# A change to a kernel

A Trainium2 kernel in raw Bass. Each change is traced through the code before it is run; then its result is given, and at the end why.

## The inputs

The reference program's inputs, by name, type and shape:

~~~text
x: float32 [4096, 512]
adj: float32 [4096, 4096]
L0_gnn_Wq: float32 [512, 512]
L0_gnn_bq: float32 [512]
L0_gnn_Wk: float32 [512, 512]
L0_gnn_bk: float32 [512]
L0_gnn_Wv: float32 [512, 512]
L0_gnn_bv: float32 [512]
L1_gnn_W: float32 [8, 512, 64]
L1_gnn_b: float32 [8, 64]
L1_gnn_a_self: float32 [8, 64]
L1_gnn_a_neigh: float32 [8, 64]
~~~

## The kernel

This version passes the check below. Parts that the changes do not touch are left out, as marked.

~~~python
from contextlib import ExitStack
import concourse.bass as bass
from concourse import mybir
ALU = mybir.AluOpType
ACT = mybir.ActivationFunctionType
AX = mybir.AxisListType
F32 = mybir.dt.float32
F16 = mybir.dt.float16
U32 = mybir.dt.uint32
P = 128
LN2 = 0.6931471805599453
def adj_resnorm_kernel(nc, x, adj, wq, bq, wk, wv, bv, w1, b1, a_self, a_neigh, out):
    N, D = x.shape
    H, _, DH = w1.shape
    NT = N // P
    KC = D // P
    CH = 512
    NCH = N // CH
    JB = CH // P
    NG = NT // JB
    NQ = 4
    QW = N // NQ
    SLOTS = 3
    assert D == 512 and N % CH == 0 and H * DH == D and NT % 3 == 2 and NG % 2 == 0
    W_UP = 32.0
    XT_UP = 0.125
    Y_UP = 8.0
    XV_UP = 32.0
    X1_UP = 8.0
    B_UP = 16.0
    P_LOG2 = 14
    HALF_SCALE = 0.5 / float(D) ** 0.5
    NEG_INF = -1.0e10
    EPS = 1.0e-5
    ctx = ExitStack()
    with ctx:
        def sb(name, shape, dt):
            return ctx.enter_context(nc.sbuf_tensor(name, shape, dt))
        def sem(name):
            return ctx.enter_context(nc.semaphore(name))
        def dram(name, shape, dt):
            return nc.dram_tensor(name, shape, dt, kind="Internal").ap()
        xT = sb("xT", [P, 2, KC, N], F16)
        xv = sb("xv", [P, 2, NT, D], F16)
        ring = sb("ring", [P, SLOTS, N], F32)
# ... lines 46 to 48 left out
        eT = sb("eT", [P, QW], F32)
# ... lines 50 to 85 left out
        pT = ring[:, :, :].bitcast(F16).rearrange("p s (q a n) -> p s q a n", q=NQ, a=2)
# ... lines 87 to 90 left out
        w16 = ring[:, 2, :].bitcast(F16).rearrange("p (w a c n) -> p w a c n", w=2, a=2, c=KC)
        ybuf = ring[:, 2, N // 2:N].bitcast(F16).rearrange("p (j a c n) -> p j a c n", j=JB, a=2, c=KC)
        wvf = xv[:, 0, 24:32, :].bitcast(F32).rearrange("p (c b) n -> p c (b n)", c=KC)
        w1f = xv[:, 1, 24:32, :].bitcast(F32).rearrange("p (c b) n -> p c (b n)", c=KC)
        prod = [xv[:, a, 16:24, :].bitcast(F32).rearrange("p (c b) n -> p c (b n)", c=KC) for a in range(2)]
        ab = [eT[:, s * D:(s + 1) * D] for s in range(2)]
        yf = [res, post]
        usq = top2[:, :, :].rearrange("p t k -> p (t k)")[:, 0:KC * 2 * H]
        brf = yq[:, :, :, :].bitcast(F32).rearrange("p a c n -> p (a c n)")
        brh = postT[:, 0, :, :].rearrange("p c n -> p (c n)")
        brl = postT[:, 1, :, :].rearrange("p c n -> p (c n)")
        S = [ctx.enter_context(nc.psum_tensor(f"S{k}", [P, CH], F32)) for k in range(3)]
        PT = [ctx.enter_context(nc.psum_tensor(f"PT{k}", [P, CH], F32)) for k in range(2)]
        O = ctx.enter_context(nc.psum_tensor("O", [P, CH], F32))
        T = ctx.enter_context(nc.psum_tensor("T", [P, CH], F32))
        VF = ctx.enter_context(nc.psum_tensor("VF", [P, CH], F32))
        SC = [S[0], S[1], S[2], PT[0]]
        y_d = dram("y_scratch", [N, 2 * KC * P], F16)
        x1_d = dram("x1_scratch", [N, D], F32)
        f_d = dram("feats_scratch", [N, D], F32)
        wqk_in = [sem(f"wqk_in{o}") for o in range(KC)]
        bq_in, bq_hi, bq_lo, csum_set = map(sem, ("bq_in", "bq_hi", "bq_lo", "csum_set"))
        wv_in, w1_in, small_in, a_in = map(sem, ("wv_in", "w1_in", "small_in", "a_in"))
        xs_in = [sem("xs_in0"), sem("xs_in1")]
        const_set, brf_zero = sem("const_set"), sem("brf_zero")
        sel_set = sem("sel_set")
        ident_zero, ident_set = sem("ident_zero"), sem("ident_set")
        w_hi, w_lo = sem("w_hi"), sem("w_lo")
        m_ready, m_hi, m_lo = sem("m_ready"), sem("m_hi"), sem("m_lo")
# ... lines 120 to 122 left out
        br_hi, br_lo, br_set = sem("br_hi"), sem("br_lo"), sem("br_set")
        prod_set, u_set, usq_set, usum_ready, thr_set = map(sem, ("prod_set", "u_set", "usq_set", "usum_ready", "thr_set"))
        onesq_set = sem("onesq_set")
        xt_ready, xt_hi, xt_lo = sem("xt_ready"), sem("xt_hi"), sem("xt_lo")
        yp_ready, y_f, y_hi, y_lo = sem("yp_ready"), sem("y_f"), sem("y_hi"), sem("y_lo")
        xv_hi, xv_lo = sem("xv_hi"), sem("xv_lo")
        y_out = sem("y_out")
        adj_in = sem("adj_in")
        y_in, res_in, x1_out, f_out = map(sem, ("y_in", "res_in", "x1_out", "f_out"))
        s_ready, s_used = sem("s_ready"), sem("s_used")
        rmax_set, shift_set = sem("rmax_set"), sem("shift_set")
        p_ready, rsum_set, rinv_set = sem("p_ready"), sem("rsum_set"), sem("rinv_set")
        pt_ready, pt_hi, pt_lo, pv_done = map(sem, ("pt_ready", "pt_hi", "pt_lo", "pv_done"))
        ctx_set, ctxT_ready, ctxT_hi, ctxT_lo = map(sem, ("ctx_set", "ctxT_ready", "ctxT_hi", "ctxT_lo"))
        v_ready, h_set, stats_set, mv_set, ve_set, rstd_set = map(
            sem, ("v_ready", "h_set", "stats_set", "mv_set", "ve_set", "rstd_set"))
        x1_set, x1T_ready, x1T_hi, x1T_lo = map(sem, ("x1_set", "x1T_ready", "x1T_hi", "x1T_lo"))
        f_ready, f_set = sem("f_ready"), sem("f_set")
        cand_set, cidx_set = sem("cand_set"), sem("cidx_set")
        top_set, gidx_set, pickf_set, scan_set = map(sem, ("top_set", "gidx_set", "pickf_set", "scan_set"))
        ok_chain, count_ready, flag_set = sem("ok_chain"), sem("count_ready"), sem("flag_set")
        NE = NT // JB
        x1r_in = [sem(f"x1r_in{e}") for e in range(NE)]
        got_in = [sem(f"got_in{e}") for e in range(NE)]
        e_sum, e_stats, e_mv, e_sd, e_chain, e_rstd, e_out, out_done = map(
# ... lines 148 to 158 left out
        onesq = x1r[:, NT - JB, 0:P]
# ... lines 160 to 174 left out
        def if_general(eng, path, from_one=()):
            eng.wait_ge(flag_set, 1)
            with eng.register("proven") as proven:
                eng.reg_load(proven, flag[0:1, 0:1])
                with eng.If_ne(proven, N):
                    eng.wait_ge(out_done, 16 * NE)
                    for semaphore in from_one:
                        eng.sem_inc(semaphore, 1)
                    path()
        block = ctx.enter_context(nc.Block())
        def run_steps(eng, step, rounds, first=2):
            for s in range(first):
                step(s, s)
            with eng.Fori(0, rounds) as i:
                for k in range(3):
                    step(i * 3 + (first + k), first + k)
            for s in range(first + 3 * rounds, NT + 2):
                step(s, s)
# ... lines 193 to 212 left out
        def _(sp):
# ... lines 214 to 218 left out
            def load_x(g, k):
                sp.dma_start(xs[k % 2], x[bass.ds(g * (JB * P), JB * P), :]
                             .rearrange("(j p) n -> p j n", p=P)).then_inc(xs_in[k % 2], 16)
# ... lines 222 to 231 left out
            for kc in range(KC):
                sp.dma_start(w1f[:, kc, :].rearrange("p (h d) -> p h d", h=H),
                             w1[:, kc * P:(kc + 1) * P, :].rearrange("h p d -> p h d")).then_inc(w1_in, 16)
            sp.wait_ge(m_ready, KC)
            load_x(1, 1)
            def store_queries(g):
                sp.wait_ge(y_lo, (g + 1) * KC)
                sp.dma_start(y_d[bass.ds(g * (JB * P), JB * P), :].rearrange("(j p) m -> p j m", p=P),
                             ybuf.rearrange("p j a c n -> p j (a c n)")).then_inc(y_out, 16)
            def group(g, k):
                sp.wait_ge(xt_ready, (g + 1) * KC)
                sp.wait_ge(xv_hi, g + 1)
                sp.wait_ge(xv_lo, g + 1)
                load_x(g + 2, k)
                store_queries(g)
# ... lines 247 to 264 left out
            sp.wait_ge(adj_in, 16)
            sp.dma_start(ring[:, 1, :], adj[P:2 * P, :]).then_inc(adj_in, 16)
            def step(s, c):
                if 1 <= c < NT - 1:
                    if c >= 2:
                        sp.wait_ge(pv_done, s - 1)
                    sp.wait_ge(adj_in, s * 16 + 16)
                    sp.dma_start(ring[:, (c + 1) % SLOTS, :], adj[bass.ds((s + 1) * P, P), :]
                                 ).then_inc(adj_in, 16)
                if c >= 2:
                    sp.wait_ge(x1_set, s - 1)
                    sp.dma_start(x1_d[bass.ds((s - 2) * P, P), :], res[:, :]).then_inc(x1_out, 16)
                if c < NT - 1 and c != 1:
                    sp.wait_ge(s_ready, (s + 1) * NCH)
                    sp.dma_start(yq_flat, y_d[bass.ds((s + 1 + (c == 0)) * P, P), :]).then_inc(y_in, 16)
                if 1 <= c <= NT:
                    if c >= 2:
                        sp.wait_ge(x1_out, (s - 1) * 16)
                        sp.wait_ge(x1T_ready, s - 1)
                    else:
                        sp.wait_ge(y_lo, KC * NG)
                    sp.dma_start(res[:, :], x[bass.ds((s - 1) * P, P), :]).then_inc(res_in, 16)
                if c >= 2:
                    sp.wait_ge(f_set, s - 1)
                    sp.dma_start(f_d[bass.ds((s - 2) * P, P), :], post[:, :]).then_inc(f_out, 16)
                if c == NT:
                    sp.wait_ge(s_ready, NT * NCH)
                    for e in range(NE - 1):
                        load_x1(e)
            def load_x1(e):
                sp.dma_start(x1r[:, e * JB:(e + 1) * JB, :],
                             x1_d[e * JB * P:(e + 1) * JB * P, :].rearrange("(j p) n -> p j n", p=P)
                             ).then_inc(x1r_in[e], 16)
# ... lines 298 to 331 left out
        def _(pool):
            pool.memset(brf[:, :], 0.0).then_inc(brf_zero, 1)
            pool.memset(ident[:, :], 0.0).then_inc(ident_zero, 1)
            pool.wait_ge(ident_zero, 1)
            pool.affine_select(out=ident[:, :], in_=ident[:, :], compare_op=ALU.not_equal, fill=1.0,
                               base=0, pattern=[[-1, P]], channel_multiplier=1).then_inc(ident_set, 1)
            pool.memset(ones[:, :], 1.0)
            pool.memset(eps[:, :], EPS)
            pool.memset(mhalf[:, :], -0.5)
            for q in range(NQ):
                last = pool.memset(offs[:, q, :], float(q * QW))
            last.then_inc(const_set, 1)
            pool.wait_ge(w1_in, 16 * KC)
            pool.wait_ge(a_in, 32)
            for k in range(2):
                for kc in range(KC):
                    pool.tensor_tensor(prod[k][:, kc, :], w1f[:, kc, :], ab[k], ALU.mult).then_inc(prod_set, 1)
            def step(s, c):
                if c >= 2:
                    pool.wait_ge(mv_set, s - 1)
                    pool.tensor_tensor(ve[:, :], mv[:, 1:2], eps[:, :], ALU.add).then_inc(ve_set, 1)
                    pool.wait_ge(ve_set, s - 1)
                    pool.tensor_tensor(rstd[:, :], ve[:, :], mhalf[:, :], ALU.pow).then_inc(rstd_set, 1)
            with pool.Fori(2, NT + 1) as s:
                step(s, 2)
            pool.wait_ge(s_ready, NT * NCH)
            pool.memset(onesq, 1.0).then_inc(onesq_set, 1)
            step(NT + 1, NT + 1)
            pool.wait_ge(f_out, 16 * NT)
            pool.wait_ge(scan_set, 2 * NT)
            for t in range(NT):
                pool.indirect_dma_start(out=got[:, t, :], out_offset=None, in_=f_d,
                                        in_offset=bass.IndirectOffsetOnAxis(ap=pick[:, t:t + 1], axis=0)
                                        ).then_inc(got_in[t // JB], 16)
            def general():
                with pool.Fori(0, NT) as t:
                    pool.wait_ge(gh_mv, t + 1)
                    pool.tensor_tensor(ve[:, :], mv[:, 1:2], eps[:, :], ALU.add).then_inc(gh_ve, 1)
                    pool.wait_ge(gh_ve, t + 1)
                    pool.tensor_tensor(rstd[:, :], ve[:, :], mhalf[:, :], ALU.pow).then_inc(gh_rstd, 1)
            if_general(pool, general)
        @block.tensor
        def _(pe):
            Y = [S[0], S[1], S[2], VF]
            X = [PT[0], PT[1], O, T]
            def split_product(psum, sta, mov, n, first=True, last=True):
                for k in range(n):
                    for a, b in ((0, 0), (0, 1), (1, 0)):
                        mm = pe.matmul(psum, sta(a, k), mov(b, k), start=(first and k == 0 and a + b == 0),
                                       stop=(last and k == n - 1 and a == 1))
                return mm
            for o in range(KC):
                pe.wait_ge(w_lo, o + 1)
                for ic in range(KC):
# ... lines 386 to 388 left out
                    if o == KC - 1:
                        mm.then_inc(m_ready, 1)
            pe.wait_ge(bq_lo, 1)
            for jc in range(KC):
                for o in range(KC):
                    for a in range(2):
                        mm = pe.matmul(T[:, 2 * jc:2 * jc + 2], w16[:, 1, a, o, jc * P:(jc + 1) * P], bq16[:, o, :],
                                       start=(o + a == 0), stop=(o == KC - 1 and a == 1))
            mm.then_inc(c_ready, 1)
            pe.wait_ge(ident_set, 1)
            def transposed(g, c):
                pe.wait_ge(xs_in[c % 2], (g - c % 2) * 8 + 16)
                for kc in range(KC):
                    if c >= 1:
                        pe.wait_ge(xt_lo, g * KC + (kc + 1 - KC))
                    if c == 1:
                        pe.wait_ge(wvT_lo, kc + 1)
                    if c == 0 and kc == KC - 1:
                        pe.wait_ge(csum_set, 1)
                    for j in range(JB):
                        mm = pe.transpose(X[kc][:, j * P:(j + 1) * P], xs[c % 2][:, j, kc * P:(kc + 1) * P],
                                          ident[:, :])
                    mm.then_inc(xt_ready, 1)
            def queries(g, c, jcs):
                pe.wait_ge(xt_lo, g * KC + KC)
                if c == 0:
                    pe.wait_ge(m_lo, KC)
                for jc in jcs:
                    if c >= 1:
                        pe.wait_ge(y_hi, g * KC + (jc + 1 - KC))
                    split_product(Y[jc][:, :], lambda a, k: m16[:, a, k, jc * P:(jc + 1) * P],
                                  lambda b, k: xT[:, b, k, bass.ds(g * CH, CH)], KC).then_inc(yp_ready, 1)
            def between(n):
                if n == 0:
                    pe.wait_ge(wv_in, 16)
                    for ic in range(KC):
                        for o in range(KC):
                            mm = pe.transpose(X[ic][:, o * P:(o + 1) * P], wvf[:, o, ic * P:(ic + 1) * P], ident[:, :])
                        mm.then_inc(wvT_ready, 1)
            run_groups(pe, transposed, queries, between)
            def scores(s, c, k):
                if k == 0:
                    pe.wait_ge(y_in, s * 16 + 16)
                    if c == 0:
                        pe.wait_ge(y_hi, KC * NG)
                n = c * NCH + k
                if n >= len(SC):
                    pe.wait_ge(s_used, s * NCH + (k + 1 - len(SC)))
                tile_queries = postT if c == 1 else yq
                split_product(SC[n % len(SC)][:, :], lambda a, kc: tile_queries[:, a, kc, :],
                              lambda b, kc: xT[:, b, kc, k * CH:(k + 1) * CH], KC).then_inc(s_ready, 1)
            def values(t, c, g):
                pe.wait_ge(pt_lo, t * NQ + (g // 2 + 1))
                if g == 0 and c >= 1:
                    pe.wait_ge(ctx_set, t)
                first = (g % 2) * CH
                mm = split_product(O[:, :], lambda a, j: pT[:, c % SLOTS, g // 2, a, first + j * P:first + (j + 1) * P],
                                   lambda b, j: xv[:, b, g * JB + j, :], JB, g == 0, g == NCH - 1)
                if g == NCH - 1:
                    mm.then_inc(pv_done, 1)
            def transpose_ctx(t):
                pe.wait_ge(ctx_set, t + 1)
                for kc in range(KC):
                    mm = pe.transpose(T[:, kc * P:(kc + 1) * P], post[:, kc * P:(kc + 1) * P], ident[:, :])
                mm.then_inc(ctxT_ready, 1)
            def project_values(t, c):
                pe.wait_ge(ctxT_lo, t + 1)
                if c >= 1:
                    pe.wait_ge(f_set, t)
                pe.matmul(VF[:, :], sel_v[:, :], brow[:, :], start=True, stop=False)
                split_product(VF[:, :], lambda a, k: postT[:, a, k, :], lambda b, k: wvT[:, b, k, :], KC, False
                              ).then_inc(v_ready, 1)
            def transpose_x1(t):
                pe.wait_ge(x1_set, t + 1)
                for kc in range(KC):
                    mm = pe.transpose(T[:, kc * P:(kc + 1) * P], res[:, kc * P:(kc + 1) * P], ident[:, :])
                mm.then_inc(x1T_ready, 1)
            def feats(t):
                pe.wait_ge(x1T_lo, t + 1)
                pe.matmul(VF[:, :], sel_b[:, :], brow[:, :], start=True, stop=False)
                split_product(VF[:, :], lambda a, k: postT[:, a, k, :], lambda b, k: w1s[:, b, k, :], KC, False
                              ).then_inc(f_ready, 1)
            def step(s, c):
                score, value, follow = c < NT, 1 <= c <= NT, c >= 2
                for k in range(NCH):
                    if score:
                        scores(s, c, k)
                    if follow and k == 1:
                        transpose_ctx(s - 2)
                    if follow and k == 3:
                        project_values(s - 2, c - 2)
                    if follow and k == 6:
                        transpose_x1(s - 2)
                for g in range(NCH):
                    if value:
                        values(s - 1, c - 1, g)
                    if follow and g == 1:
                        feats(s - 2)
                if c == NT:
                    pe.wait_ge(s_used, NT * NCH)
                    pe.wait_ge(onesq_set, 1)
                    pe.matmul(S[1][:, 0:1], onesq, usum[:, :], start=True, stop=True).then_inc(usum_ready, 1)
            pe.wait_ge(br_set, 1)
            pe.wait_ge(sel_set, 1)
# ... lines 493 to 496 left out
            def general():
                with pe.Fori(0, NT) as t:
                    pe.wait_ge(gx_in, t * 16 + 16)
                    pe.wait_ge(gT_copied, t + 1)
                    for kc in range(KC):
                        mm = pe.transpose(T[:, kc * P:(kc + 1) * P], res[:, kc * P:(kc + 1) * P], ident[:, :])
                    mm.then_inc(gT_ready, 1)
                    pe.wait_ge(gT_copied, t + 2)
                    pe.wait_ge(ge_copied, t * 2 + 1)
# ... lines 506 to 508 left out
                    for kc in range(KC):
                        mm = pe.matmul(S[1][:, 0:H], g_xT[:, kc * P:(kc + 1) * P], u[:, kc, 0:H],
                                       start=(kc == 0), stop=(kc == KC - 1))
                    mm.then_inc(ge_ready, 1)
                pe.wait_ge(gf_in, 16)
                with pe.Fori(0, H) as h:
                    with pe.Fori(0, NT) as t:
                        n = h * NT + t
                        pe.wait_ge(g_exp, n + 1)
                        for g in range(NCH):
                            pe.wait_ge(g_pc, n * NCH + max(g - 1, 0) + 1)
                            for j in range(JB):
                                m = (g * JB + j) * P
                                mm = pe.transpose(PT[g % 2][:, j * P:(j + 1) * P], g_z[:, m:m + P], ident[:, :])
                            mm.then_inc(g_tr, 1)
                            pe.wait_ge(g_pc, n * NCH + (g + 1) + 1)
                            if g == 0:
                                pe.wait_ge(g_o, n + 1)
                            for j in range(JB):
                                mm = pe.matmul(O[:, 0:DH], g_p[g % 2][:, j * P:(j + 1) * P],
                                               g_feats[:, g * JB + j, bass.ds(h * DH, DH)],
                                               start=(g == 0 and j == 0), stop=(g == NCH - 1 and j == JB - 1))
                            mm.then_inc(g_mm, 1)
            if_general(pe, general, (gT_ready, ge_ready, g_tr, g_mm))
        @block.scalar
        def _(act):
            Y = [S[0], S[1], S[2], VF]
            X = [PT[0], PT[1], O, T]
            def scaled(dst, src, scale):
                return nc.scalar.activation(dst, src, ACT.Copy, scale=scale)
            for o in range(KC):
                act.wait_ge(wqk_in[o], 32)
                scaled(w16[:, :, 0, o, :], wf[:, :, o, :], W_UP).then_inc(w_hi, 1)
            act.wait_ge(bq_in, 16)
            scaled(bq16[:, :, 0], bqc[:, :], B_UP).then_inc(bq_hi, 1)
            for ic in range(KC):
                act.wait_ge(m_ready, ic + 1)
                scaled(m16[:, 0, ic, :], Y[ic][:, :], 1.0 / W_UP).then_inc(m_hi, 1)
            def transposed(g, c):
                for kc in range(KC):
                    act.wait_ge(xt_ready, g * KC + (kc + 1))
                    scaled(xT[:, 0, kc, bass.ds(g * CH, CH)], X[kc][:, :], XT_UP).then_inc(xt_hi, 1)
                act.wait_ge(xs_in[c % 2], (g - c % 2) * 8 + 16)
                scaled(xv[:, 0, bass.ds(g * JB, JB), :], xs[c % 2], XV_UP).then_inc(xv_hi, 1)
            def queries(g, c, jcs):
                for jc in jcs:
# ... lines 555 to 559 left out
                    nc.scalar.activation(yf[jc % 2][:, :], Y[jc][:, :], ACT.Identity, bias=c8[:, jc:jc + 1],
                                         scale=HALF_SCALE * Y_UP / (W_UP * XT_UP)).then_inc(y_f, 1)
                    if jc == 0:
                        if c >= 1:
# ... lines 564 to 566 left out
                    nc.scalar.activation(ybuf[:, :, 0, jc, :], Y[jc][:, :].rearrange("p (j n) -> p j n", j=JB),
                                         ACT.Identity, bias=c8[:, jc:jc + 1],
                                         scale=HALF_SCALE * Y_UP / (W_UP * XT_UP)).then_inc(y_hi, 1)
            def between(n):
                if n == 0:
                    for ic in range(KC):
                        act.wait_ge(wvT_ready, ic + 1)
                        scaled(wvT[:, 0, ic, :], X[ic][:, :], W_UP).then_inc(wvT_hi, 1)
                if n == 1:
                    act.wait_ge(w1_in, 16 * KC)
                    scaled(w1s[:, 0], w1f, W_UP).then_inc(w1_hi, 1)
                if n == 3:
                    act.wait_ge(w1_lo, 1)
                    act.wait_ge(u_set, 2)
            run_groups(act, transposed, queries, between)
            def exponentials(s, c, q):
                if q == 0:
                    act.wait_ge(shift_set, s + 1)
                    if c >= 1:
                        act.wait_ge(rsum_set, s)
                row = ring[:, c % SLOTS, q * QW:(q + 1) * QW]
                nc.scalar.activation(row, row, ACT.Exp, bias=shift[:, :], scale=2.0,
                                     accum_out=sums[:, q:q + 1]).then_inc(p_ready, 1)
            def exponentials_hi(t, c, q):
                act.wait_ge(pt_ready, t * NQ + (q + 1))
                scaled(pT[:, c % SLOTS, q, 0, :], eT[:, :], 1.0).then_inc(pt_hi, 1)
            def step(s, c):
                score, value, follow = c < NT, 1 <= c <= NT, c >= 2
                if follow:
                    act.wait_ge(ctxT_ready, s - 1)
                    if c >= 3:
                        act.wait_ge(f_ready, s - 2)
                    scaled(postT[:, 0].rearrange("p c n -> p (c n)"), T[:, :], 1.0).then_inc(ctxT_hi, 1)
                    act.wait_ge(x1T_ready, s - 1)
                    scaled(postT[:, 0].rearrange("p c n -> p (c n)"), T[:, :], X1_UP).then_inc(x1T_hi, 1)
                if score:
                    for q in range(NQ):
                        exponentials(s, c, q)
                    exponentials_hi(s, c, 0)
                if follow:
                    act.wait_ge(f_ready, s - 1)
                    scaled(post[:, :], VF[:, :], 1.0 / (W_UP * X1_UP)).then_inc(f_set, 1)
                if score:
                    for q in range(1, NQ):
                        exponentials_hi(s, c, q)
                if value:
                    act.wait_ge(pv_done, s)
                    act.wait_ge(rinv_set, s)
                    if c >= 2:
                        act.wait_ge(f_out, s * 16 - 16)
                    nc.scalar.activation(post[:, :], O[:, :], ACT.Identity, scale=rinv[:, :]).then_inc(ctx_set, 1)
            run_steps(act, step, NT // 3)
            def normalise(e):
                act.wait_ge(e_rstd, e + 1)
                for t in range(e * JB, (e + 1) * JB):
                    nc.scalar.activation(got[:, t, :], got[:, t, :], ACT.Identity, bias=e_nm[:, t:t + 1],
                                         scale=e_r[:, t:t + 1]).then_inc(e_out, 1)
            for e in range(NE):
                tiles = slice(e * JB, (e + 1) * JB)
# ... lines 626 to 630 left out
            def general():
                with act.Fori(0, NT) as t:
                    act.wait_ge(gT_ready, t + 2)
                    act.wait_ge(ge_ready, t + 1)
                    scaled(g_xT, T[:, :], 1.0).then_inc(gT_copied, 1)
                with act.Fori(0, H) as h:
                    with act.Fori(0, NT) as t:
# ... lines 638 to 641 left out
                        for g in range(NCH):
                            act.wait_ge(g_tr, n * NCH + (g + 1) + 1)
                            act.wait_ge(g_mm, n * NCH + max(g - 1, 0) + 1)
                            scaled(g_p[g % 2], PT[g % 2][:, :], 1.0).then_inc(g_pc, 1)
            if_general(act, general, (gT_copied, g_pc))
        @block.vector
        def _(dve):
            Y = [S[0], S[1], S[2], VF]
            X = [PT[0], PT[1], O, T]
            def lo_part(dst, src, scale, hi):
                return dve.scalar_tensor_tensor(out=dst, in0=src, scalar=scale, in1=hi, op0=ALU.mult,
                                                op1=ALU.subtract)
# ... lines 654 to 656 left out
            dve.memset(sel_b[64:P, :], W_UP * X1_UP / B_UP).then_inc(sel_set, 1)
            def wait_apart(semaphore, value):
                dve.wait_ge(semaphore, value)
                dve.nop(nofuse=True)
            for o in range(KC):
# ... lines 662 to 674 left out
            def between(n):
# ... lines 676 to 679 left out
                if n == 1:
# ... lines 681 to 685 left out
                    for k in range(4):
                        last = dve.tensor_copy(brow[32 * k:32 * k + 32, :], (brl if k % 2 else brh)[32 * k:32 * k + 32, :])
                    last.then_inc(br_set, 1)
                if n == 2:
                    dve.wait_ge(w1_hi, 1)
# ... lines 691 to 710 left out
            def transposed(g, c):
                for kc in range(KC):
                    dve.wait_ge(xt_hi, g * KC + (kc + 1))
                    cols = bass.ds(g * CH, CH)
                    lo_part(xT[:, 1, kc, cols], X[kc][:, :], XT_UP, xT[:, 0, kc, cols]).then_inc(xt_lo, 1)
                dve.wait_ge(xv_hi, g + 1)
                tiles = bass.ds(g * JB, JB)
                lo_part(xv[:, 1, tiles, :].rearrange("p t n -> p (t n)"), xs[c % 2].rearrange("p t n -> p (t n)"),
                        XV_UP, xv[:, 0, tiles, :].rearrange("p t n -> p (t n)")).then_inc(xv_lo, 1)
            def queries(g, c, jcs):
                for jc in jcs:
                    dve.wait_ge(y_hi, g * KC + (jc + 1))
                    src = yf[jc % 2][:, :].rearrange("p (j n) -> p j n", j=JB)
                    dve.tensor_tensor(ybuf[:, :, 1, jc, :], src, ybuf[:, :, 0, jc, :], ALU.subtract).then_inc(y_lo, 1)
            def scan(t, c, q):
                if q == 0:
                    wait_apart(adj_in, t * 16 + 16)
                part = ring[:, c % SLOTS, q * QW:(q + 1) * QW]
                dve.max(cand[:, q, :], part).then_inc(cand_set, 1)
                wait_apart(cand_set, t * NQ + (q + 1))
                dve.max_index(cidx[:, q, :], cand[:, q, :], part).then_inc(cidx_set, 1)
            def scan_row(t):
                cf = cand[:, :, :].rearrange("p q k -> p (q k)")
                gf = gidx[:, :, :].rearrange("p q k -> p (q k)")
                wait_apart(cand_set, t * NQ + NQ)
                dve.max(top8[:, :], cf).then_inc(top_set, 1)
                dve.wait_ge(cidx_set, t * NQ + NQ)
                dve.tensor_tensor(gf, cidx[:, :, :].rearrange("p q k -> p (q k)"),
                                  offs[:, :, :].rearrange("p q k -> p (q k)"), ALU.add).then_inc(gidx_set, 1)
                dve.wait_ge(top_set, t + 1)
                dve.wait_ge(gidx_set, t + 1)
                dve.scalar_tensor_tensor(out=gf, in0=cf, scalar=top8[:, 0:1], in1=gf, op0=ALU.is_equal,
                                         op1=ALU.mult, accum_out=pickf[:, :]).then_inc(pickf_set, 1)
                dve.tensor_copy(top2[:, bass.ds(t, 1), :].rearrange("p t k -> p (t k)"), top8[:, 0:2]
                                ).then_inc(scan_set, 1)
                dve.wait_ge(pickf_set, t + 1)
                dve.tensor_scalar(pick[:, bass.ds(t, 1)], pickf[:, :], float(N - 1), None, ALU.min
                                  ).then_inc(scan_set, 1)
            def beside(s, c, k):
                if c == 0 and 3 <= k < 3 + NQ:
                    scan(1, 1, k - 3)
                if c == 0 and k == 3 + NQ:
                    scan_row(1)
                if c == 1 and k % 2 == 0:
                    transpose_quarter(0, 0, k // 2)
                    exponentials_lo(0, 0, k // 2)
                if 1 <= c < NT - 1 and k in (5, 6):
                    scan(s + 1, c + 1, k - 5)
            def logits(s, c, k):
                if k == 0:
                    dve.wait_ge(cidx_set, s * NQ + NQ)
                wait_apart(s_ready, s * NCH + (k + 1))
                part = ring[:, c % SLOTS, k * CH:(k + 1) * CH]
                dve.tensor_tensor_reduce(out=part, in0=SC[(c * NCH + k) % len(SC)][:, :], in1=part, scale=1.0,
                                         scalar=-3.0e38, op0=ALU.add, op1=ALU.max,
                                         accum_out=cmax[:, k:k + 1]).then_inc(s_used, 1)
                beside(s, c, k)
            def step(s, c):
                score, value, follow = c < NT, 1 <= c <= NT, c >= 2
                if score:
                    logits(s, c, 0)
                if value:
                    dve.wait_ge(p_ready, s * NQ)
                    dve.tensor_reduce(rsum[:, :], sums[:, :], AX.X, ALU.add).then_inc(rsum_set, 1)
                if score:
                    logits(s, c, 1)
                if value:
                    dve.wait_ge(rsum_set, s)
                    if c >= 2:
                        dve.wait_ge(ctx_set, s - 1)
                    dve.reciprocal(rinv[:, :], rsum[:, :]).then_inc(rinv_set, 1)
                if follow:
# ... lines 783 to 809 left out
                    lo_part(postT[:, 1].rearrange("p c n -> p (c n)"), T[:, :], X1_UP,
                            postT[:, 0].rearrange("p c n -> p (c n)")).then_inc(x1T_lo, 1)
                if score:
                    logits(s, c, 7)
                    dve.wait_ge(s_used, (s + 1) * NCH)
                    dve.tensor_reduce(rmax[:, :], cmax[:, :], AX.X, ALU.max).then_inc(rmax_set, 1)
                    dve.wait_ge(rmax_set, s + 1)
                    if c >= 1:
                        dve.wait_ge(p_ready, s * NQ)
                    dve.tensor_scalar(shift[:, :], rmax[:, :], -2.0, P_LOG2 * LN2, ALU.mult, ALU.add
                                      ).then_inc(shift_set, 1)
                for q in range(NQ):
                    if score and c >= 1:
                        transpose_quarter(s, c, q)
                    if 1 <= c < NT - 1 and q < 2:
                        scan(s + 1, c + 1, q + 2)
                    if 1 <= c < NT - 1 and q == 2:
                        scan_row(s + 1)
                    if score and c >= 1:
                        exponentials_lo(s, c, q)
            def transpose_quarter(t, c, q):
                if c + q > 0:
                    dve.wait_ge(pt_lo, t * NQ + q)
                wait_apart(p_ready, t * NQ + (q + 1))
                src = ring[:, c % SLOTS, q * QW:(q + 1) * QW].rearrange("p (m b i) -> p m b i", b=4, i=32)
                dst = eT[:, :].rearrange("p (m b i) -> p m b i", b=4, i=32)
                for a in range(4):
                    for b in range(4):
                        last = dve.transpose(dst[32 * b:32 * b + 32, :, a, :], src[32 * a:32 * a + 32, :, b, :])
                last.then_inc(pt_ready, 1)
            def exponentials_lo(t, c, q):
                dve.wait_ge(pt_hi, t * NQ + (q + 1))
                dve.tensor_tensor(pT[:, c % SLOTS, q, 1, :], eT[:, :], pT[:, c % SLOTS, q, 0, :], ALU.subtract
                                  ).then_inc(pt_lo, 1)
            def prove_single():
                t2 = top2[:, :, :].rearrange("p t k -> p (t k)")
                mask, mag = okw[:, 64:128], okw[:, 128:192]
                by_row = mask.rearrange("p (t k) -> p t k", k=2)
                need, gap = okw[:, 192:224], okw[:, 224:256]
                steps = [0]
                def then(ins):
                    steps[0] += 1
                    ins.then_inc(ok_chain, 1)
                    dve.wait_ge(ok_chain, steps[0])
                dve.wait_ge(usum_ready, 1)
                dve.tensor_scalar(thr[:, :], S[1][:, 0:1], 64.0, 64.0 + 200.0, ALU.mult, ALU.add).then_inc(thr_set, 1)
                dve.wait_ge(thr_set, 1)
                dve.wait_ge(scan_set, 2 * NT)
                then(dve.tensor_scalar(mask, t2, -1.0, 1.0, ALU.mult, ALU.add))
                then(dve.tensor_scalar(mask, mask, NEG_INF, None, ALU.mult))
                then(dve.scalar_tensor_tensor(out=mag, in0=mask, scalar=-1.0, in1=mask, op0=ALU.mult, op1=ALU.max))
                by_row_mag = mag.rearrange("p (t k) -> p t k", k=2)
                then(dve.tensor_tensor(need, by_row_mag[:, :, 0], by_row_mag[:, :, 1], ALU.add))
                then(dve.tensor_scalar(need, need, 2.0 ** -22, thr[:, :], ALU.mult, ALU.add))
                then(dve.tensor_tensor(gap, by_row[:, :, 0], by_row[:, :, 1], ALU.subtract))
                then(dve.tensor_tensor(gap, gap, need, ALU.is_ge))
                then(dve.tensor_reduce(okw[:, 0:1], gap, AX.X, ALU.add))
# ... lines 867 to 905 left out
            def general():
# ... lines 907 to 913 left out
                with dve.Fori(0, H) as h:
                    with dve.Fori(0, NT) as t:
# ... lines 916 to 922 left out
                        dve.wait_ge(gnb_in, h * 16 + 16)
                        dve.wait_ge(g_tr, n * NCH + 1)
                        dve.tensor_scalar(g_z, g_nb, thr[:, :], None, ALU.add).then_inc(g_z_set, 1)
                        dve.wait_ge(g_z_set, n + 2)
# ... lines 927 to 936 left out
                        dve.wait_ge(g_inv, n * 3 + 2)
                        dve.wait_ge(g_mm, n * NCH + NCH + 1)
                        dve.tensor_scalar(g_row, O[:, 0:DH], rinv[:, :], None, ALU.mult).then_inc(g_inv, 1)
                        dve.wait_ge(g_inv, n * 3 + 3)
# ... lines 941 to 955 left out
_INS = ["x", "adj", "L0_gnn_Wq", "L0_gnn_bq", "L0_gnn_Wk", "L0_gnn_Wv", "L0_gnn_bv", "L1_gnn_W", "L1_gnn_b",
        "L1_gnn_a_self", "L1_gnn_a_neigh"]
def kernel(**inputs):
# ... lines 959 to 963 left out
    for name in _INS:
        a = np.ascontiguousarray(inputs[name])
        arrays[f"in_{name}"] = a
        args.append(nc.dram_tensor(f"in_{name}", a.shape, mybir.dt.from_np(a.dtype), kind="ExternalInput").ap())
    out = nc.dram_tensor("out", inputs["x"].shape, F32, kind="ExternalOutput").ap()
# ... lines 969 to 972 left out
~~~

## The check

Each version is built for the chip and then run in the instruction-level simulator with its race detector on. The run must end, and the outputs must be finite and agree with the reference within bounds. A version can fail by a data race, a semaphore race, a deadlock, NaN or inf, wrong values, a read of memory that it has not written, or a refusal by the build. The simulator fills memory that was never written with NaN and refuses most reads of bytes that still belong to an earlier tile. The race detector takes semaphore waits and drains, with what follows from them, as order. Queue order serves between TensorE's matmuls and transposes, except in the row-tile case below; on another engine it does not order a compute instruction's write after an earlier compute instruction's read, whatever the distance. It also counts as data races, when nothing orders them, two engines on one PSUM bank and 32-partition quadrant, reads included; two matmuls from different row tiles of one tiling mode into one bank and quadrant; and two Pool instructions in which different Q7 cores both read or both write the same 16 partitions, the cores being counted from each operand's start partition. A wait on an engine's compute instruction covers its earlier compute instructions. Most reads of SBUF or PSUM bytes last written under another tensor's name are refused, padding included.

## Change 1, to the kernel above

~~~diff
--- before.py
+++ after.py
@@ -100,11 +100,12 @@
         brh = postT[:, 0, :, :].rearrange("p c n -> p (c n)")
         brl = postT[:, 1, :, :].rearrange("p c n -> p (c n)")
         S = [ctx.enter_context(nc.psum_tensor(f"S{k}", [P, CH], F32)) for k in range(3)]
-        PT = [ctx.enter_context(nc.psum_tensor(f"PT{k}", [P, CH], F32)) for k in range(2)]
+        pt_banks = ctx.enter_context(nc.psum_tensor("PT", [P, 2 * CH], F32))
+        PT = [pt_banks[:, 0:CH], pt_banks[:, CH:2 * CH]]
         O = ctx.enter_context(nc.psum_tensor("O", [P, CH], F32))
         T = ctx.enter_context(nc.psum_tensor("T", [P, CH], F32))
         VF = ctx.enter_context(nc.psum_tensor("VF", [P, CH], F32))
-        SC = [S[0], S[1], S[2], PT[0]]
+        ET = [eT, pt_banks]
         y_d = dram("y_scratch", [N, 2 * KC * P], F16)
         x1_d = dram("x1_scratch", [N, D], F32)
         f_d = dram("feats_scratch", [N, D], F32)
@@ -132,7 +133,8 @@
         s_ready, s_used = sem("s_ready"), sem("s_used")
         rmax_set, shift_set = sem("rmax_set"), sem("shift_set")
         p_ready, rsum_set, rinv_set = sem("p_ready"), sem("rsum_set"), sem("rinv_set")
-        pt_ready, pt_hi, pt_lo, pv_done = map(sem, ("pt_ready", "pt_hi", "pt_lo", "pv_done"))
+        pt_ready, pt_hi, pv_done = sem("pt_ready"), sem("pt_hi"), sem("pv_done")
+        pt_lo = [sem("pt_lo_even"), sem("pt_lo_odd")]
         ctx_set, ctxT_ready, ctxT_hi, ctxT_lo = map(sem, ("ctx_set", "ctxT_ready", "ctxT_hi", "ctxT_lo"))
         v_ready, h_set, stats_set, mv_set, ve_set, rstd_set = map(
             sem, ("v_ready", "h_set", "stats_set", "mv_set", "ve_set", "rstd_set"))
@@ -346,17 +348,24 @@
             for k in range(2):
                 for kc in range(KC):
                     pool.tensor_tensor(prod[k][:, kc, :], w1f[:, kc, :], ab[k], ALU.mult).then_inc(prod_set, 1)
+            def exponentials_lo(t, c, q):
+                pool.wait_ge(pt_hi, t * NQ + (q + 1))
+                pool.tensor_tensor(pT[:, c % SLOTS, q, 1, :], eT[:, :], pT[:, c % SLOTS, q, 0, :], ALU.subtract
+                                   ).then_inc(pt_lo[0], 1)
             def step(s, c):
-                if c >= 2:
+                score, value, follow = c < NT, 1 <= c <= NT, c >= 2
+                if follow:
                     pool.wait_ge(mv_set, s - 1)
                     pool.tensor_tensor(ve[:, :], mv[:, 1:2], eps[:, :], ALU.add).then_inc(ve_set, 1)
                     pool.wait_ge(ve_set, s - 1)
                     pool.tensor_tensor(rstd[:, :], ve[:, :], mhalf[:, :], ALU.pow).then_inc(rstd_set, 1)
-            with pool.Fori(2, NT + 1) as s:
-                step(s, 2)
-            pool.wait_ge(s_ready, NT * NCH)
-            pool.memset(onesq, 1.0).then_inc(onesq_set, 1)
-            step(NT + 1, NT + 1)
+                if c == NT:
+                    pool.wait_ge(s_ready, NT * NCH)
+                    pool.memset(onesq, 1.0).then_inc(onesq_set, 1)
+                if score:
+                    for q in range(0, NQ, 2):
+                        exponentials_lo(s, c, q)
+            run_steps(pool, step, NT // 3)
             pool.wait_ge(f_out, 16 * NT)
             pool.wait_ge(scan_set, 2 * NT)
             for t in range(NT):
@@ -432,17 +441,18 @@
                     if c == 0:
                         pe.wait_ge(y_hi, KC * NG)
                 n = c * NCH + k
-                if n >= len(SC):
-                    pe.wait_ge(s_used, s * NCH + (k + 1 - len(SC)))
+                if n >= 3:
+                    pe.wait_ge(s_used, s * NCH + (k - 2))
                 tile_queries = postT if c == 1 else yq
-                split_product(SC[n % len(SC)][:, :], lambda a, kc: tile_queries[:, a, kc, :],
+                split_product(S[n % 3][:, :], lambda a, kc: tile_queries[:, a, kc, :],
                               lambda b, kc: xT[:, b, kc, k * CH:(k + 1) * CH], KC).then_inc(s_ready, 1)
             def values(t, c, g):
-                pe.wait_ge(pt_lo, t * NQ + (g // 2 + 1))
+                q = g // 2
+                pe.wait_ge(pt_lo[q % 2], t * (NQ // 2) + (q // 2 + 1))
                 if g == 0 and c >= 1:
                     pe.wait_ge(ctx_set, t)
                 first = (g % 2) * CH
-                mm = split_product(O[:, :], lambda a, j: pT[:, c % SLOTS, g // 2, a, first + j * P:first + (j + 1) * P],
+                mm = split_product(O[:, :], lambda a, j: pT[:, c % SLOTS, q, a, first + j * P:first + (j + 1) * P],
                                    lambda b, j: xv[:, b, g * JB + j, :], JB, g == 0, g == NCH - 1)
                 if g == NCH - 1:
                     mm.then_inc(pv_done, 1)
@@ -477,7 +487,7 @@
                         transpose_ctx(s - 2)
                     if follow and k == 3:
                         project_values(s - 2, c - 2)
-                    if follow and k == 6:
+                    if follow and k == 7:
                         transpose_x1(s - 2)
                 for g in range(NCH):
                     if value:
@@ -589,7 +599,7 @@
                                      accum_out=sums[:, q:q + 1]).then_inc(p_ready, 1)
             def exponentials_hi(t, c, q):
                 act.wait_ge(pt_ready, t * NQ + (q + 1))
-                scaled(pT[:, c % SLOTS, q, 0, :], eT[:, :], 1.0).then_inc(pt_hi, 1)
+                scaled(pT[:, c % SLOTS, q, 0, :], ET[q % 2][:, :], 1.0).then_inc(pt_hi, 1)
             def step(s, c):
                 score, value, follow = c < NT, 1 <= c <= NT, c >= 2
                 if follow:
@@ -597,6 +607,9 @@
                     if c >= 3:
                         act.wait_ge(f_ready, s - 2)
                     scaled(postT[:, 0].rearrange("p c n -> p (c n)"), T[:, :], 1.0).then_inc(ctxT_hi, 1)
+                if value:
+                    exponentials_hi(s - 1, c - 1, NQ - 1)
+                if follow:
                     act.wait_ge(x1T_ready, s - 1)
                     scaled(postT[:, 0].rearrange("p c n -> p (c n)"), T[:, :], X1_UP).then_inc(x1T_hi, 1)
                 if score:
@@ -607,7 +620,7 @@
                     act.wait_ge(f_ready, s - 1)
                     scaled(post[:, :], VF[:, :], 1.0 / (W_UP * X1_UP)).then_inc(f_set, 1)
                 if score:
-                    for q in range(1, NQ):
+                    for q in range(1, NQ - 1):
                         exponentials_hi(s, c, q)
                 if value:
                     act.wait_ge(pv_done, s)
@@ -746,27 +759,52 @@
                 dve.wait_ge(pickf_set, t + 1)
                 dve.tensor_scalar(pick[:, bass.ds(t, 1)], pickf[:, :], float(N - 1), None, ALU.min
                                   ).then_inc(scan_set, 1)
+            def transpose_quarter(t, c, q, halves=(0, 1)):
+                if 0 in halves:
+                    if c * NQ + q >= 2:
+                        dve.wait_ge(pt_lo[q % 2], t * (NQ // 2) + q // 2)
+                    wait_apart(p_ready, t * NQ + (q + 1))
+                src = ring[:, c % SLOTS, q * QW:(q + 1) * QW].rearrange("p (m b i) -> p m b i", b=4, i=32)
+                dst = ET[q % 2][:, :].rearrange("p (m b i) -> p m b i", b=4, i=32)
+                for half in halves:
+                    for a in (2 * half, 2 * half + 1):
+                        for b in range(4):
+                            last = dve.transpose(dst[32 * b:32 * b + 32, :, a, :], src[32 * a:32 * a + 32, :, b, :])
+                if 1 in halves:
+                    last.then_inc(pt_ready, 1)
+            def exponentials_lo(t, c, q):
+                dve.wait_ge(pt_hi, t * NQ + (q + 1))
+                dve.tensor_tensor(pT[:, c % SLOTS, q, 1, :], pt_banks[:, :], pT[:, c % SLOTS, q, 0, :], ALU.subtract
+                                  ).then_inc(pt_lo[1], 1)
             def beside(s, c, k):
                 if c == 0 and 3 <= k < 3 + NQ:
                     scan(1, 1, k - 3)
                 if c == 0 and k == 3 + NQ:
                     scan_row(1)
-                if c == 1 and k % 2 == 0:
-                    transpose_quarter(0, 0, k // 2)
-                    exponentials_lo(0, 0, k // 2)
-                if 1 <= c < NT - 1 and k in (5, 6):
-                    scan(s + 1, c + 1, k - 5)
+                if c == 1:
+                    transpose_quarter(0, 0, k // 2, (k % 2,))
+                    if k == 4:
+                        exponentials_lo(0, 0, 1)
+                if c >= 2 and k in (2, 3):
+                    transpose_quarter(s - 1, c - 1, NQ - 1, (k - 2,))
+                if c >= 2 and k == 4:
+                    exponentials_lo(s - 1, c - 1, NQ - 1)
+                if 2 <= c < NT - 1 and k in (4, 6):
+                    scan(s + 1, c + 1, (k - 4) // 2)
             def logits(s, c, k):
                 if k == 0:
                     dve.wait_ge(cidx_set, s * NQ + NQ)
                 wait_apart(s_ready, s * NCH + (k + 1))
                 part = ring[:, c % SLOTS, k * CH:(k + 1) * CH]
-                dve.tensor_tensor_reduce(out=part, in0=SC[(c * NCH + k) % len(SC)][:, :], in1=part, scale=1.0,
+                dve.tensor_tensor_reduce(out=part, in0=S[(c * NCH + k) % 3][:, :], in1=part, scale=1.0,
                                          scalar=-3.0e38, op0=ALU.add, op1=ALU.max,
                                          accum_out=cmax[:, k:k + 1]).then_inc(s_used, 1)
                 beside(s, c, k)
             def step(s, c):
                 score, value, follow = c < NT, 1 <= c <= NT, c >= 2
+                if c == NT:
+                    transpose_quarter(s - 1, c - 1, NQ - 1)
+                    exponentials_lo(s - 1, c - 1, NQ - 1)
                 if score:
                     logits(s, c, 0)
                 if value:
@@ -819,28 +857,16 @@
                     dve.tensor_scalar(shift[:, :], rmax[:, :], -2.0, P_LOG2 * LN2, ALU.mult, ALU.add
                                       ).then_inc(shift_set, 1)
                 for q in range(NQ):
-                    if score and c >= 1:
+                    if c == 1 and q == 0:
+                        exponentials_lo(0, 0, NQ - 1)
+                    if score and c >= 1 and q < NQ - 1:
                         transpose_quarter(s, c, q)
-                    if 1 <= c < NT - 1 and q < 2:
-                        scan(s + 1, c + 1, q + 2)
-                    if 1 <= c < NT - 1 and q == 2:
+                    if score and c >= 1 and q == 2:
+                        exponentials_lo(s, c, 1)
+                    if c == 1 or 2 <= c < NT - 1 and q < 2:
+                        scan(s + 1, c + 1, q if c == 1 else q + 2)
+                    if c == 1 and q == NQ - 1 or 2 <= c < NT - 1 and q == 2:
                         scan_row(s + 1)
-                    if score and c >= 1:
-                        exponentials_lo(s, c, q)
-            def transpose_quarter(t, c, q):
-                if c + q > 0:
-                    dve.wait_ge(pt_lo, t * NQ + q)
-                wait_apart(p_ready, t * NQ + (q + 1))
-                src = ring[:, c % SLOTS, q * QW:(q + 1) * QW].rearrange("p (m b i) -> p m b i", b=4, i=32)
-                dst = eT[:, :].rearrange("p (m b i) -> p m b i", b=4, i=32)
-                for a in range(4):
-                    for b in range(4):
-                        last = dve.transpose(dst[32 * b:32 * b + 32, :, a, :], src[32 * a:32 * a + 32, :, b, :])
-                last.then_inc(pt_ready, 1)
-            def exponentials_lo(t, c, q):
-                dve.wait_ge(pt_hi, t * NQ + (q + 1))
-                dve.tensor_tensor(pT[:, c % SLOTS, q, 1, :], eT[:, :], pT[:, c % SLOTS, q, 0, :], ALU.subtract
-                                  ).then_inc(pt_lo, 1)
             def prove_single():
                 t2 = top2[:, :, :].rearrange("p t k -> p (t k)")
                 mask, mag = okw[:, 64:128], okw[:, 128:192]
~~~

### Trace

1. Hunks in order.
 - PSUM: `PT0`/`PT1` become one `PT` tensor [P, 1024] with two slices. `SC` goes, and `ET = [eT, pt_banks]` is new.
 - Semaphores: `pt_lo` becomes a pair, even and odd.
 - Pool: gains `exponentials_lo` for q = 0, 2, and its loop becomes `run_steps`.
 - PE: scores cycle over S[0..2]. `values` waits on the pair. `transpose_x1` moves from k = 6 to k = 7.
 - ACT: `exponentials_hi` reads `ET[q % 2]`, and quarter 3 moves to the next step.
 - DVE: `transpose_quarter` is split into halves. Odd low parts stay on DVE. Quarter 3 is deferred. Scans are rescheduled.

2. Space and shapes. Banks: S 3, PT 2, O, T and VF 1 each, total 8. `xv[:, :, 24:32]` with NT % 3 == 2 fits NT = 32, so N = 4096, QW = 1024 = 2*CH and ET[1] matches eT. X[0], X[1] and PT elements are now access patterns, and slicing them again is the usual form. `PT` is the only name for those bytes in every printed use.

3. Operand legality.
 - The DVE transposes write fp32 to PSUM, a 4-byte dtype as the Trainium skill's PSUM page requires for VectorE.
 - Its transpose table lists SBUF as the DVE destination but states no prohibition on PSUM. That is a remaining risk for the build.
 - ACT reads 1024 fp32 over two banks; the skill's errata page says one instruction may read several banks.
 - The odd `tensor_tensor` has one PSUM input and one SBUF input, within the one-PSUM-input rule.
 - Pool reads eT and pT, both SBUF, starting at partition 0, so each core stays on its own 16 partitions.

4. Score banks. n = c*8+k, bank n % 3, wait `s_used >= s*8+k-2`. At c=0, k=3: bank 0, wait 1, so logit 0 has been read. At s=c=1, k=0: n=8, bank 2, last used by n=5, wait 6, correct. In the rolled loop s ≡ c mod 3, so s*8+k and c*8+k agree mod 3. PE and DVE therefore never share a bank. At k=0, c=0 the wait `y_hi, KC*NG` covers the earlier Y use.

5. First write of PT by DVE (step 1, q=1) has no `pt_lo` wait, since c*NQ+q = 1. Can it race with the setup reads of X[0], X[1]? ACT's `xt_hi` reads precede DVE's `xt_lo`. PE `queries` waits `xt_lo`, and its later scores raise `s_ready`, which DVE waits on in `logits`. For wvT, PE waits `wvT_lo` at c == 1. DVE's own reads are thus ordered through PE.

6. Order of `pt_ready` and `pt_hi`. DVE step 1: k=0,1 give q0; 2,3 q1; 4,5 q2; 6,7 q3, so `pt_ready` reaches 4. The loop then gives (1,0), (1,1), (1,2), reaching 7. Step 2 k=2,3 give (1,3), reaching 8. ACT: hi(0,0..2) in step 0, hi(0,3) in step 1, then hi(1,0..2), then hi(1,3) in step 2. Both run in quarter order, so `t * NQ + (q + 1)` names the right one. All 16 blocks are covered, because the halves take a = 0,1 and 2,3.

7. Reuse of eT and PT.
 - Even q: wait `pt_lo[0] >= 2t + q//2`. For (1,0) that is 2, meaning Pool finished (0,2). Pool waited `pt_hi`, so ACT's read is covered too.
 - Odd q: (0,3) waits pt_lo[1] >= 1, raised by `exponentials_lo(0, 0, 1)` at k=4, before k=6. (1,1) waits 2, raised at q == 0 by `exponentials_lo(0, 0, NQ - 1)`, before the transpose.
 - (s-1,3) at k=2 waits 2(s-1)+1, raised at q == 2 of the previous step.
 - DVE and ACT never read PT together, since the low part waits `pt_hi`. Each `pt_lo` semaphore has a single incrementing engine.

8. Overwriting ring by pT. hi writes quarter q after `pt_ready`, so the transposes' reads are done; the low part follows `pt_hi`. Slot reload: SP at step s waits `pv_done, s - 1`, i.e. values(s-2). PE there had waited pt_lo[0] and pt_lo[1] at 2(s-2)+2, which covers both writers.

9. Deadlock, step 1. DVE at k=4 waits pt_lo[0] >= 1: Pool(0,0) needs pt_hi 1, ACT hi(0,0) needs pt_ready 1, given at k=1. At k=4 the low part of q1 needs pt_hi 2, from pt_ready 2 at k=3. At k=6, pt_lo[1] = 1 is met. ACT step 1 begins with hi(0,3), met at k=7, before it needs shift_set 2. No cycle appears.

10. Deadlock, middle step s.
 - DVE k=4 waits pt_hi 4s, i.e. hi(s-1,3), placed after ACT's `ctxT_ready` copy. PE gives that at k=1 after `ctx_set, s-1`, from the end of ACT step s-1.
 - That needed pv_done s-1, so values(s-2) with its quarter 3 done at DVE step s-1, k=4. Closed.
 - ACT's `x1T_hi` now follows hi(s-1,3), which DVE feeds at k=3.
 - `transpose_x1` after scores 7 needs logits 0..4; DVE takes `x1T_lo` just before logits 7. The lines between logits 1 and that point are left out, so how many logits precede it is not shown. The numbering leaves 2 to 6 there.
 - ACT between hi(s,0) and hi(s,1) waits `f_ready, s-1`; PE feats runs after values g=1, needing only pt_lo[0] 2(s-1)+1, from Pool in step s-1.

11. Pool. `run_steps` with 10 rounds covers 0..31, then 32 and 33. At step s it waits `mv_set` before (s,0); its prior item (s-1,2) needs only hi(s-1,2) from ACT step s-1, so rstd for step s is not held up. At c == NT the memset follows the step-32 rstd, the same order as the removed code.

12. End. At c == NT, DVE starts with (31,3): pt_lo[1] 63 was raised in step 31, p_ready 128 is met, and pt_hi 128 comes from ACT step 32 after ctxT_ready 31, which needs nothing from DVE step 32. PE values(31) then find 64 in both counters.

13. Scans. c=1: four scans in the q loop and the row at q=3. c>=2: k=4 and 6 give 0,1, the loop gives 2,3, and the row comes at q=2. The counts stay NQ per tile and in order, all before `logits(s+1, ., 0)`, which waits `cidx_set`. The DVE driver for the last steps is left out; the bound `c < NT - 1` is kept.

14. Weighing. Counts, banks and waits close in every traced trip. The riskiest new access is the DVE transpose into PT while ACT and DVE also read it, closed by `dve.wait_ge(pt_lo[q % 2], t * (NQ // 2) + q // 2)` and the `pt_hi` wait. The remaining doubts are builder acceptance of a transpose into two PSUM banks, and the unseen logits lines. The forecast is a pass.

Verdict before the run: it passes the check (chance of passing: 80 in 100).

### Result

The version passed the check.

## Why change 1 passed

A near version was refused by the build:

~~~text
ValueError: I-487 (InstTensorTensor): ins[0], tensor 'PT', is in PSUM, which the Pool engine (nc.gpsimd) cannot read or write, and the compiler refuses it. Issue this instruction on nc.vector or nc.scalar, or give it a tensor in SBUF
  line 369, in _: run_steps(pool, step, NT // 3)
  line 188, in run_steps: step(s, s)
  line 368, in step: exponentials_lo(s, c, q)
  line 352, in exponentials_lo: pool.tensor_tensor(pT[:, c % SLOTS, q, 1, :], ET[q % 2][:, :], pT[:, c % SLOTS, q, 0, :], ALU.subtract
~~~

From that version to this one:

~~~diff
--- before.py
+++ after.py
@@ -134,5 +134,6 @@
         rmax_set, shift_set = sem("rmax_set"), sem("shift_set")
         p_ready, rsum_set, rinv_set = sem("p_ready"), sem("rsum_set"), sem("rinv_set")
-        pt_ready, pt_hi, pt_lo, pv_done = map(sem, ("pt_ready", "pt_hi", "pt_lo", "pv_done"))
+        pt_ready, pt_hi, pv_done = sem("pt_ready"), sem("pt_hi"), sem("pv_done")
+        pt_lo = [sem("pt_lo_even"), sem("pt_lo_odd")]
         ctx_set, ctxT_ready, ctxT_hi, ctxT_lo = map(sem, ("ctx_set", "ctxT_ready", "ctxT_hi", "ctxT_lo"))
         v_ready, h_set, stats_set, mv_set, ve_set, rstd_set = map(
@@ -350,10 +351,8 @@
             def exponentials_lo(t, c, q):
                 pool.wait_ge(pt_hi, t * NQ + (q + 1))
-                pool.tensor_tensor(pT[:, c % SLOTS, q, 1, :], ET[q % 2][:, :], pT[:, c % SLOTS, q, 0, :], ALU.subtract
-                                   ).then_inc(pt_lo, 1)
+                pool.tensor_tensor(pT[:, c % SLOTS, q, 1, :], eT[:, :], pT[:, c % SLOTS, q, 0, :], ALU.subtract
+                                   ).then_inc(pt_lo[0], 1)
             def step(s, c):
                 score, value, follow = c < NT, 1 <= c <= NT, c >= 2
-                if value:
-                    exponentials_lo(s - 1, c - 1, NQ - 1)
                 if follow:
                     pool.wait_ge(mv_set, s - 1)
@@ -365,5 +364,5 @@
                     pool.memset(onesq, 1.0).then_inc(onesq_set, 1)
                 if score:
-                    for q in range(NQ - 1):
+                    for q in range(0, NQ, 2):
                         exponentials_lo(s, c, q)
             run_steps(pool, step, NT // 3)
@@ -449,9 +448,10 @@
                               lambda b, kc: xT[:, b, kc, k * CH:(k + 1) * CH], KC).then_inc(s_ready, 1)
             def values(t, c, g):
-                pe.wait_ge(pt_lo, t * NQ + (g // 2 + 1))
+                q = g // 2
+                pe.wait_ge(pt_lo[q % 2], t * (NQ // 2) + (q // 2 + 1))
                 if g == 0 and c >= 1:
                     pe.wait_ge(ctx_set, t)
                 first = (g % 2) * CH
-                mm = split_product(O[:, :], lambda a, j: pT[:, c % SLOTS, g // 2, a, first + j * P:first + (j + 1) * P],
+                mm = split_product(O[:, :], lambda a, j: pT[:, c % SLOTS, q, a, first + j * P:first + (j + 1) * P],
                                    lambda b, j: xv[:, b, g * JB + j, :], JB, g == 0, g == NCH - 1)
                 if g == NCH - 1:
@@ -763,5 +763,5 @@
                 if 0 in halves:
                     if c * NQ + q >= 2:
-                        dve.wait_ge(pt_lo, t * NQ + (q - 1))
+                        dve.wait_ge(pt_lo[q % 2], t * (NQ // 2) + q // 2)
                     wait_apart(p_ready, t * NQ + (q + 1))
                 src = ring[:, c % SLOTS, q * QW:(q + 1) * QW].rearrange("p (m b i) -> p m b i", b=4, i=32)
@@ -773,4 +773,8 @@
                 if 1 in halves:
                     last.then_inc(pt_ready, 1)
+            def exponentials_lo(t, c, q):
+                dve.wait_ge(pt_hi, t * NQ + (q + 1))
+                dve.tensor_tensor(pT[:, c % SLOTS, q, 1, :], pt_banks[:, :], pT[:, c % SLOTS, q, 0, :], ALU.subtract
+                                  ).then_inc(pt_lo[1], 1)
             def beside(s, c, k):
                 if c == 0 and 3 <= k < 3 + NQ:
@@ -780,6 +784,10 @@
                 if c == 1:
                     transpose_quarter(0, 0, k // 2, (k % 2,))
+                    if k == 4:
+                        exponentials_lo(0, 0, 1)
                 if c >= 2 and k in (2, 3):
                     transpose_quarter(s - 1, c - 1, NQ - 1, (k - 2,))
+                if c >= 2 and k == 4:
+                    exponentials_lo(s - 1, c - 1, NQ - 1)
                 if 2 <= c < NT - 1 and k in (4, 6):
                     scan(s + 1, c + 1, (k - 4) // 2)
@@ -797,4 +805,5 @@
                 if c == NT:
                     transpose_quarter(s - 1, c - 1, NQ - 1)
+                    exponentials_lo(s - 1, c - 1, NQ - 1)
                 if score:
                     logits(s, c, 0)
@@ -849,6 +858,10 @@
                                       ).then_inc(shift_set, 1)
                 for q in range(NQ):
+                    if c == 1 and q == 0:
+                        exponentials_lo(0, 0, NQ - 1)
                     if score and c >= 1 and q < NQ - 1:
                         transpose_quarter(s, c, q)
+                    if score and c >= 1 and q == 2:
+                        exponentials_lo(s, c, 1)
                     if c == 1 or 2 <= c < NT - 1 and q < 2:
                         scan(s + 1, c + 1, q if c == 1 else q + 2)
~~~

The easiest place to break was the odd staging buffer. `ET = [eT, pt_banks]` puts the transposes of quarters 1 and 3 in PSUM while the change also moves low parts to Pool, and the Trainium skill's PSUM page says that GpSimd cannot touch PSUM.

The near version let Pool read `ET[q % 2]` for `range(NQ - 1)`. At q = 1 that is tensor `PT`, and the build refused I-487 for `ins[0]` in PSUM. Here Pool reads `eT[:, :]` over `range(0, NQ, 2)`, and a DVE `exponentials_lo` reads `pt_banks`, one PSUM input beside one SBUF input. The skill page and the message agree on the rule.

With two engines producing low parts, one `pt_lo` count would not tell which quarter had finished. The pair gives each count one producer. Pool raises `pt_lo[0]` and DVE raises `pt_lo[1]`. The reuse wait `dve.wait_ge(pt_lo[q % 2], t * (NQ // 2) + q // 2)` gives 2 for (1, 0) and for (1, 1), and 63 for (31, 3). Each low part first waits on `pt_hi`, so ACT's read of the buffer is covered as well. A Pool and DVE split on a single `pt_lo` was not run.

On a chip. No chip run of this version is shown, and a pass in the simulator leaves that open.

The trace in hindsight. The forecast was right. Steps 3 and 7 decided it: "Pool reads eT and pT, both SBUF" is the point the near version broke, and the paired counts close the reuse. One statement is false. Step 10 says of PE before feats "needing only pt_lo[0] 2(s-1)+1"; `values` at g = 0 also waits `ctx_set` at s-1, and `feats` waits `x1T_lo` at s-1. Both are met in step s: `ctx_set` s-1 is already needed at k = 1.

The result settles step 3's doubt for this build: the DVE transposes into the two-bank `PT` were accepted. It also shows that the left-out logits lines and DVE driver, named in steps 10 and 13, did not stop the run.

To carry over. When a staging buffer alternates between SBUF and PSUM and work moves to Pool, check every index Pool can select for a PSUM operand. If the work is then split between two engines and the waits must tell which part has finished, check that one count still can, or that each producer has its own count and every wait is rescaled to it.
